# A change to a kernel

A Trainium2 kernel in Tile for eight cores. Each change is traced through the code before it is run; then its result is given, and at the end why.

## The inputs

From the reference program:

~~~python
kernel_name = 'mk_xattn_ffn_d1_seqx_r8_cacaa6'
~~~

The reference program's inputs, by name, type and shape, before any split over the cores:

~~~text
x: bfloat16 [128, 64, 128]
ctx_1024: bfloat16 [128, 64, 128]
L0_xattn_w: bfloat16 [1, 1, 128]
L0_xattn_u: bfloat16 [1, 1, 128]
L0_ffn_Ws1: bfloat16 [128, 512]
L0_ffn_bs1: bfloat16 [512]
L0_ffn_Ws2: bfloat16 [256, 128]
L0_ffn_bs2: bfloat16 [128]
L0_ffn_We1: bfloat16 [12, 128, 768]
L0_ffn_be1: bfloat16 [12, 768]
L0_ffn_We2: bfloat16 [12, 384, 128]
L0_ffn_be2: bfloat16 [12, 128]
L0_ffn_Wr: bfloat16 [128, 12]
L0_ffn_br: bfloat16 [12]
~~~

## The kernel

This version passes the check below.

~~~python
import concourse.tile as tile
from concourse import mybir, bass
from concourse.libnrt import PhysicalAddress, logical_to_physical_core_id
from concourse.replica_groups import get_dma_mask_from_physical
dt = mybir.dt
AF = mybir.ActivationFunctionType
OP = mybir.AluOpType
AX = mybir.AxisListType
F32, BF, FH = dt.float32, dt.bfloat16, dt.float16
E, CAP, TAU, OVF = 12, 256, 1.5, 13
def input_shard_spec():
    s = ("core_a", "core_b", "hbm")
    return {"x": (s, None, None), "ctx_1024": (s, None, None)}
def kernel(tc, ins, outs):
    nc = tc.nc
    V, A, T, G = nc.vector, nc.scalar, nc.tensor, nc.gpsimd
    out = outs[0]
    with (
        tc.tile_pool(name="sb", bufs=1) as sb,
        tc.tile_pool(name="wk", bufs=2) as wk,
        tc.tile_pool(name="pacc", bufs=1, space=bass.MemoryType.PSUM) as pacc,
        tc.tile_pool(name="ps", bufs=6, space=bass.MemoryType.PSUM) as ps,
    ):
        def bank(shape, dtype=F32):
            return ps.tile(shape, dtype, name="bk", tag="bk")
        c_sb = [sb.tile([128, 4, 128], BF, name="c_sb%d" % h) for h in range(2)]
        x_sb = [sb.tile([128, 4, 128], BF, name="x_sb%d" % h) for h in range(2)]
        tokv = lambda t: t.rearrange("b t d -> (b t) d").rearrange("(h p k) d -> h p k d", h=2, k=4)
        wu = sb.tile([128, 2], BF, name="wu")
        nc.scalar.dma_start(wu[:, 0:1], ins["L0_xattn_w"].rearrange("a b c -> c (a b)"))
        nc.scalar.dma_start(c_sb[1][:], tokv(ins["ctx_1024"])[1])
        A.preload_act_table_set("natural_log_exp_and_others")
        nc.sync.dma_start(c_sb[0][:], tokv(ins["ctx_1024"])[0])
        nc.sync.dma_start(x_sb[0][:], tokv(ins["x"])[0])
        nc.sync.dma_start(wu[:, 1:2], ins["L0_xattn_u"].rearrange("a b c -> c (a b)"))
        nc.sync.dma_start(x_sb[1][:], tokv(ins["x"])[1])
        wr = sb.tile([128, E], BF, name="wr")
        nc.sync.dma_start(wr[:], ins["L0_ffn_Wr"][:])
        ws1 = sb.tile([128, 512], BF, name="ws1")
        nc.sync.dma_start(ws1[:], ins["L0_ffn_Ws1"][:])
        ws2 = sb.tile([128, 2, 128], BF, name="ws2")
        nc.sync.dma_start(ws2[:], ins["L0_ffn_Ws2"].rearrange("(p c) d -> p c d", c=2))
        bs1 = sb.tile([128, 2, 2], BF, name="bs1")
        nc.sync.dma_start(bs1[:], ins["L0_ffn_bs1"].rearrange("(a p c) -> p a c", a=2, c=2))
        be1 = sb.tile([E, 768], BF, name="be1")
        nc.sync.dma_start(be1[:], ins["L0_ffn_be1"][:])
        brow = sb.tile([128, 14, 128], BF, name="brow")
        w1 = sb.tile([128, E, 768], BF, name="w1")
        w2 = sb.tile([128, E, 3, 128], BF, name="w2")
        for q in range(4):
            s = slice(3 * q, 3 * q + 3)
            nc.sync.dma_start(w1[:, s, :], ins["L0_ffn_We1"][s].rearrange("e d h -> d e h"))
            nc.sync.dma_start(w2[:, s], ins["L0_ffn_We2"][s].rearrange("e (p c) d -> p e c d", c=3))
        ones = sb.tile([128, 128], BF, name="ones")
        ident = sb.tile([128, 128], BF, name="ident")
        V.memset(ones[:], 1.0)
        G.affine_select(ident[:], ones[:], [[1, 128]], OP.is_equal, 0.0, base=0, channel_multiplier=-1)
        W = sb.tile([128, 9, 128], BF, name="W")
        G.tensor_copy(W[:, 3, :], ident[:])
        G.tensor_copy(W[:, 5, :], ident[:])
        V.memset(brow[:].rearrange("p a b -> p (a b)").bitcast(F32), 0.0)
        onf = sb.tile([128, 256], F32, name="onf")
        V.memset(onf[:], 1.0)
        eps = sb.tile([128, 1], F32, name="eps")
        V.memset(eps[:], 1e-5)
        neg = sb.tile([128, 1], F32, name="neg")
        V.memset(neg[:], -1.0)
        idx = sb.tile([128, 208], dt.uint16, name="idx")
        V.memset(idx[:, 192:208], 0)
        nc.sync.dma_start(brow[0:1, 0:12, :], ins["L0_ffn_be2"][:].unsqueeze(0))
        nc.sync.dma_start(brow[0:1, 13, 0:E], ins["L0_ffn_br"][:].unsqueeze(0))
        nc.sync.dma_start(brow[0:1, 12, :], ins["L0_ffn_bs2"][:].unsqueeze(0))
        c128 = sb.tile([128, 1], F32, name="c128")
        V.memset(c128[:], 128.0)
        U = sb.tile([128, 128], BF, name="U")
        G.affine_select(U[:], ones[:], [[1, 128]], OP.is_gt, 0.0, base=0, channel_multiplier=-1)
        io12 = sb.tile([128, E], F32, name="io12")
        G.iota(io12[:], [[1, E]], base=0, channel_multiplier=0, allow_small_or_imprecise_dtypes=True)
        vals = [sb.tile([128, 2, 8], FH, name="vals%d" % h) for h in range(2)]
        for h in range(2):
            G.iota(vals[h][:, 0, :], [[128, 4], [0, 2]], base=1 + 512 * h, channel_multiplier=1, allow_small_or_imprecise_dtypes=True)
        PE, ACT, DVE = mybir.EngineType.PE, mybir.EngineType.Activation, mybir.EngineType.DVE
        io256 = sb.tile([128, 256, 8], FH, name="io256")
        R = sb.tile([128, 8, 8, 16], FH, name="R")
        iof = sb.tile([128, 640], FH, name="iof")
        flg = sb.tile([128, 2, 4, 2], BF, name="flg")
        late = sb.tile([1, 1], dt.int32, name="late")
        bsc = sb.tile([128, 2, 2], F32, name="bsc")
        def moreconst():
            G.iota(io256[:], [[1, 256], [0, 8]], base=0, channel_multiplier=0, allow_small_or_imprecise_dtypes=True)
            G.tensor_copy(R[:], ident[:].rearrange("p (m q) -> p m q", m=8).unsqueeze(2).to_broadcast([128, 8, 8, 16]))
            G.iota(iof[:], [[1, 640]], base=0, channel_multiplier=0, allow_small_or_imprecise_dtypes=True)
            G.tensor_copy(bsc[:], bs1[:])
        with tc.manual_schedule(engines={PE, ACT, DVE}):
            warm = bank([128, 512])
            ewp = sb.tile([128, 5], F32, name="ewp")
            dk = sb.tile([128, 256], F32, name="dk")
            acc = [pacc.tile([128, 4, 128], F32, name="acc%d" % h) for h in range(2)]
            S = [sb.tile([128, 4, 2, 128], BF, name="S%d" % h) for h in range(2)]
            FF = [sb.tile([128, 258], BF, name="FF%d" % h) for h in range(2)]
            GG = [sb.tile([128, 258], BF, name="GG%d" % h) for h in range(2)]
            xT = [sb.tile([128, 4, 128], BF, name="xT%d" % h) for h in range(2)]
            xTa = sb.tile([128, 8, 128], BF, name="xTa")
            t = {}
            def tl(name, h, shape, dtype=F32):
                t[name, h] = sb.tile(shape, dtype, name="%s_%d" % (name, h))
                return t[name, h]
            def turn(h):
                t["cT", h] = bank([128, 4, 128], BF)
                for b in range(4):
                    T.transpose(t["cT", h][:, b, :], c_sb[h][:, b, :], ident[:])
            def addx(h):
                T.matmul(acc[h][:], ident[:], x_sb[h][:], start=True, stop=False, skip_group_check=True)
            def ek(h):
                A.activation(S[h][:, :, 0, :], t["cT", h][:], AF.Exp)
            def pv(h):
                V.tensor_tensor(S[h][:, :, 1, :], t["cT", h][:], S[h][:, :, 0, :], OP.mult)
            def zs(h):
                z = t["z", h] = bank([128, 2, 256])
                for d in range(2):
                    for b in range(4):
                        T.matmul(z[:, d, :], W[:, b if d == 0 else 3 - b, :], S[h][:, b, :, :], start=(b == 0), stop=(b == 3))
            def scan(h):
                z = t["z", h]
                V.tensor_tensor_scan(FF[h][:, 1:257], dk[:], z[:, 0, :], 0.0, OP.mult, OP.add)
                V.tensor_tensor_scan(GG[h][:, 255::-1], dk[:], z[:, 1, ::-1], 0.0, OP.mult, OP.add)
                V.memset(FF[h][:, 0:256:16], 0.0)
                V.memset(GG[h][:, 16:258:16], 0.0)
            def stat(h, tag, src, bs):
                if ("st" + tag, h) not in t:
                    tl("st" + tag, h, [128, 4, 6])
                    tl("mv" + tag, h, [128, 4, 2])
                for b in bs:
                    V.bn_stats(t["st" + tag, h][:, b, :], src(b))
            def aggr(h, tag):
                for b in range(4):
                    V.bn_aggr(t["mv" + tag, h][:, b, :], t["st" + tag, h][:, b, :])
            def stats1(h, bs=range(4)):
                stat(h, "1", lambda b: x_sb[h][:, b, :], bs)
            def stats2(h, bs=range(4)):
                stat(h, "2", lambda b: t["xb", h][b // 2][:, b % 2, :], bs)
            def rstd(h, tag):
                rs = tl("rs" + tag, h, [128, 4])
                A.activation(rs[:], t["mv" + tag, h][:, :, 1], AF.Ln, bias=eps[:])
                A.activation(rs[:], rs[:], AF.Exp, scale=-0.5)
            def er(h):
                rs, mv = t["rs1", h], t["mv1", h]
                rn, mr = tl("rn", h, [128, 4]), tl("mr", h, [128, 4])
                tl("er", h, [128, 4, 128])
                G.tensor_scalar(rn[:], rs[:], -1.0, None, OP.mult)
                G.tensor_tensor(mr[:], mv[:, :, 0], rs[:], OP.mult)
            def er2(h, bs=range(4)):
                for b in bs:
                    A.activation(t["er", h][:, b, :], x_sb[h][:, b, :], AF.Exp, bias=t["mr", h][:, b:b + 1], scale=t["rn", h][:, b:b + 1])
            def loc(h, s):
                o = t["o%d" % s, h] = bank([128, 4, 128])
                for m in range(4):
                    T.matmul(o[:], S[h][:, m, s, :], W[:, 4 - m:8 - m, :], start=(m == 0), stop=False)
            def car(h, s):
                o = t["o%d" % s, h]
                T.matmul(o[:], FF[h][:, 128 * s:128 * s + 128], W[:, 5:9, :], start=False, stop=False)
                T.matmul(o[:], GG[h][:, 1 + 128 * s:129 + 128 * s], W[:, 0:4, :], start=False, stop=True)
            def den(h, bs=slice(0, 4)):
                if ("d2", h) not in t:
                    tl("d2", h, [128, 4, 128])
                    tl("res", h, [128, 4, 128], BF)
                V.scalar_tensor_tensor(t["d2", h][:, bs], t["er", h][:, bs], 1.0, t["o0", h][:, bs], OP.add, OP.mult)
            def inv(h, bs=slice(0, 4)):
                d2 = t["d2", h]
                A.activation(d2[:, bs], d2[:, bs], AF.Ln)
                A.activation(d2[:, bs], d2[:, bs], AF.Exp, scale=-1.0)
            def res(h, bs=slice(0, 4)):
                V.tensor_tensor(t["res", h][:, bs], t["o1", h][:, bs], t["d2", h][:, bs], OP.mult)
            hi, lo = slice(2, 4), slice(0, 2)
            def addx2(h):
                xb = t["xb", h] = [bank([128, 2, 128]), bank([128, 2, 128])]
                for i, bs in ((1, hi), (0, lo)):
                    T.matmul(xb[i][:], ident[:], x_sb[h][:, bs, :], start=True, stop=False)
            def add(h, bs):
                T.matmul(t["xb", h][bs.start // 2][:], ident[:], t["res", h][:, bs, :], start=False, stop=True)
            def addr(h):
                T.matmul(acc[h][:], ident[:], t["res", h][:], start=False, stop=False, skip_group_check=True)
            def shift(h):
                V.scalar_tensor_tensor(tl("nm", h, [128, 4])[:], t["mv2", h][:, :, 0], -1.0, t["rs2", h][:], OP.mult, OP.mult)
            def apply(h, eng):
                rs, xb, nm = t["rs2", h], t["xb", h], t["nm", h]
                if ("xf", h) not in t:
                    tl("xf", h, [128, 4, 128], BF)
                    t["xp", h] = bank([128, 4, 128], BF)
                for b in (2, 3) if eng is A else (0, 1):
                    xf, rb, nb = t["xf", h][:, b, :], rs[:, b:b + 1], nm[:, b:b + 1]
                    if eng is A:
                        A.activation(xf, xb[1][:, b % 2, :], AF.Identity, bias=nb, scale=rb)
                    else:
                        V.tensor_scalar(xf, xb[0][:, b, :], rb, nb, OP.mult, OP.add)
            def turn2(h):
                for b in (2, 0, 3, 1):
                    T.transpose(t["xp", h][:, b, :], t["xf", h][:, b, :], ident[:])
            def evac(h):
                V.tensor_copy(xT[h][:], t["xp", h][:])
                G.tensor_copy(xTa[:, 4 * h:4 * h + 4, :], xT[h][:])
            def logit(h):
                lp = t["lp", h]
                for b in range(4):
                    T.matmul(lp[:, b, :], xT[h][:, b, :], wr[:], start=False, stop=(b == 3))
            def prelogit(h):
                lp = t["lp", h] = bank([128, 4, E])
                T.matmul(lp[:], ones[:], brow[:, 13:14, 0:E].to_broadcast([128, 4, E]), start=True, stop=False)
            def top(h, bs=range(4)):
                if 0 in bs:
                    tl("m8", h, [128, 4, 8])
                for b in bs:
                    V.max(t["m8", h][:, b, :], t["lp", h][:, b, :])
            def where(h):
                mi = tl("mi", h, [128, 4, 8], dt.uint32)
                for b in range(4):
                    V.max_index(mi[:, b, :], t["m8", h][:, b, :], t["lp", h][:, b, :])
            def onehot(h):
                oh = tl("oh", h, [128, 4, 2, E], BF)
                V.tensor_tensor(oh[:], io12[:].unsqueeze(1).unsqueeze(1).to_broadcast([128, 4, 2, E]), t["mi", h][:, :, 0:2].unsqueeze(3).to_broadcast([128, 4, 2, E]), OP.is_equal)
            def mark(h):
                oh = t["oh", h]
                V.tensor_tensor(tl("mk", h, [128, 4, E], BF)[:], oh[:, :, 0], oh[:, :, 1], OP.add)
            def weights(h):
                m8 = t["m8", h]
                ed = tl("ed", h, [128, 4])
                G.tensor_tensor(ed[:], m8[:, :, 0], m8[:, :, 1], OP.subtract)
                A.activation(ed[:], ed[:], AF.Tanh, scale=0.5 / TAU)
                G.tensor_scalar(vals[h][:, 1, 0::2], ed[:], 0.5, 0.5, OP.mult, OP.add)
                G.tensor_scalar(vals[h][:, 1, 1::2], ed[:], -0.5, 0.5, OP.mult, OP.add)
            def precum():
                cum = t["cum", 1] = bank([128, 5, E])
                for b in range(4):
                    T.matmul(cum[:], ones[:], t["mk", 0][:, b:b + 1, :].to_broadcast([128, 5, E]), start=(b == 0), stop=False)
            def cumul(h):
                mk = t["mk", h]
                if h == 0:
                    t["cum", 0] = bank([128, 5, E])
                cum = t["cum", h]
                T.matmul(cum[:, 0:4, :], U[:], mk[:], start=(h == 0), stop=False)
                for k in (2, 1, 0):
                    n = 4 if h and k == 0 else 3 - k
                    T.matmul(cum[:, k + 1:k + 1 + n, :], ones[:], mk[:, k:k + 1, :].to_broadcast([128, n, E]), start=False, stop=(k == 0))
            def fill():
                sh = tl("sh", 1, [128, E], BF)
                A.activation(sh[:], t["cum", 1][:, 4, :], AF.Relu, bias=c128[:], scale=-1.0)
                T.matmul(t["cum", 1][:, 1:4, :], ident[:], sh[:].unsqueeze(1).to_broadcast([128, 3, E]), start=False, stop=True, skip_group_check=True)
            def payload(h):
                Bm = tl("Bm", h, [128, 2, 8, E], FH)
                G.tensor_tensor(Bm[:], t["oh", h][:].rearrange("p b k e -> p (b k) e").unsqueeze(1).to_broadcast([128, 2, 8, E]), vals[h][:].unsqueeze(3).to_broadcast([128, 2, 8, E]), OP.mult)
            def place(h, step):
                if step == 0:
                    tmp = tl("tmp", h, [128, 4, 2, E])
                    V.tensor_tensor(tmp[:], t["cum", h][:, 0:4, :].unsqueeze(2).to_broadcast([128, 4, 2, E]), t["oh", h][:], OP.mult)
                    return
                qv = tl("qv", h, [128, 4, 2], FH)
                with nc.allow_low_precision("slot positions are integers below 2048"):
                    V.reduce_sum(qv[:], t["tmp", h][:], AX.X)
            def flag(h):
                if h == 0:
                    G.tensor_scalar(flg[:, 0, 0:3], t["qv", 0][:, 0:3], 128.0, None, OP.is_ge)
                    G.tensor_scalar(flg[:, 0, 3:4], t["qv", 0][:, 3:4], 256.0, None, OP.is_ge)
                else:
                    G.tensor_scalar(flg[:, 1], t["qv", 1][:], 256.0, None, OP.is_ge)
            def spread(h, part):
                lo = t["qv", h][:].rearrange("p b k -> p (b k)").unsqueeze(1)
                if part < 2:
                    if part == 0:
                        tl("am", h, [128, 128, 8], FH)
                    s = slice(4 * part, 4 * part + 4)
                    V.tensor_tensor(t["am", h][:, :, s], io256[:, 128 * h:128 * h + 128, 0:4], lo[:, :, s].to_broadcast([128, 128, 4]), OP.is_equal)
                else:
                    am2, o, j = tl("am2", h, [128, 128, 2], FH), 128 - 128 * h, 6 - 6 * h
                    V.tensor_tensor(am2[:], io256[:, o:o + 128, 0:2], lo[:, :, j:j + 2].to_broadcast([128, 128, 2]), OP.is_equal)
            def slots(h, part):
                if part < 2:
                    for j in range(4 * part, 4 * part + 4):
                        T.matmul(tp[:, h, :, :], t["am", h][:, :, j], t["Bm", h][:, :, j, :], start=(h + j == 0), stop=False, skip_group_check=True)
                else:
                    for j in range(2):
                        T.matmul(tp[:, 1 - h, :, :], t["am2", h][:, :, j], t["Bm", h][:, :, 6 - 6 * h + j, :], start=False, stop=(h == 1 and j == 1), skip_group_check=True)
            acts = [[sb.tile([128, 512], BF, name="acts%d%d" % (h, c)) for c in range(2)] for h in range(2)]
            def supg(h, c):
                t["pg", h, c] = bank([128, 512])
                T.matmul(t["pg", h, c][:], ws1[:, 256 + c:512:2], xT[h][:], start=True, stop=True)
            def supa(h, c):
                t["pa", h, c] = bank([128, 512])
                T.matmul(t["pa", h, c][:], ws1[:, c:256:2], xT[h][:], start=True, stop=True)
            def sup(h, c):
                supg(h, c)
                supa(h, c)
            def sact(h, c):
                gl = t["gls", h, c] = sb.tile([128, 512], BF, name="gls%d%d" % (h, c))
                A.activation(gl[:], t["pg", h, c][:], AF.Gelu, bias=bsc[:, 1, c:c + 1])
            def smul(h, c):
                V.scalar_tensor_tensor(acts[h][c][:], t["pa", h, c][:], bsc[:, 0, c:c + 1], t["gls", h, c][:], OP.add, OP.mult)
            def sdown(h):
                T.matmul(acc[h][:], ones[:], brow[:, 12:13, :].to_broadcast([128, 4, 128]), start=False, stop=False, skip_group_check=True)
                for b in range(4):
                    for c in range(2):
                        T.matmul(acc[h][:, b, :], acts[h][c][:, 128 * b:128 * b + 128], ws2[:, c, :], start=False, stop=False, skip_group_check=True)
            bcol = sb.tile([128, 72], F32, name="bcol")
            def bias(cols):
                for i in range(6):
                    o = (i // 3) * 384 + i % 3
                    T.matmul(cols[:, 12 * i:12 * i + 12], be1[:, o:o + 382:3], ident[0:E, 0:E], start=True, stop=True)
            def warmup(to, n):
                for _ in range(n):
                    T.matmul(to, ones[:], ones[:], start=True, stop=True)
            def ews(j, c, k):
                A.activation(ewp[:, j:j + 1], wu[:, c:c + 1], AF.Exp, scale=k)
            def diag(blk, j):
                V.tensor_scalar(W[:, blk, :], ident[:], ewp[:, j:j + 1], None, OP.mult)
            warmup(warm[:, 0:128], 18)
            turn(0)
            for j in range(4):
                ews(j, 0, float(j + 1))
            ek(0)
            for blk, j in ((2, 0), (1, 1), (0, 2)):
                diag(blk, j)
            turn(1)
            stats1(0, (0,))
            pv(0)
            ek(1)
            ews(4, 1, 1.0)
            A.activation(dk[:], onf[:], AF.Copy, scale=ewp[:, 3:4])
            stats1(0, (1,))
            pv(1)
            warmup(warm[:, 0:128], 8)
            zs(0)
            zs(1)
            stats1(0, (2, 3))
            aggr(0, "1")
            rstd(0, "1")
            er(0)
            diag(4, 4)
            V.tensor_copy(W[:, 6:9, :], W[:, 2::-1, :])
            V.memset(dk[:, ::16], 0.0)
            stats1(1)
            aggr(1, "1")
            er2(0)
            rstd(1, "1")
            er(1)
            moreconst()
            loc(0, 0)
            scan(0)
            loc(1, 0)
            scan(1)
            er2(1)
            car(0, 0)
            car(1, 0)
            den(0)
            den(1, hi)
            den(1, lo)
            inv(0)
            loc(0, 1)
            car(0, 1)
            loc(1, 1)
            car(1, 1)
            inv(1, hi)
            inv(1, lo)
            res(0)
            addx2(0)
            add(0, hi)
            add(0, lo)
            addx2(1)
            res(1, hi)
            add(1, hi)
            res(1, lo)
            add(1, lo)
            addx(0)
            addx(1)
            addr(0)
            addr(1)
            stats2(0)
            aggr(0, "2")
            rstd(0, "2")
            stats2(1, (2, 3, 0))
            shift(0)
            stats2(1, (1,))
            apply(0, A)
            prelogit(0)
            aggr(1, "2")
            apply(0, V)
            rstd(1, "2")
            turn2(0)
            shift(1)
            apply(1, A)
            apply(1, V)
            A.preload_act_table_set("gelu_and_others")
            evac(0)
            turn2(1)
            logit(0)
            prelogit(1)
            evac(1)
            top(0)
            where(0)
            logit(1)
            top(1, (0, 1))
            onehot(0)
            top(1, (2, 3))
            mark(0)
            where(1)
            weights(0)
            payload(0)
            cumul(0)
            precum()
            onehot(1)
            place(0, 0)
            mark(1)
            place(0, 1)
            sup(0, 0)
            cumul(1)
            weights(1)
            payload(1)
            fill()
            sact(0, 0)
            sup(0, 1)
            sact(0, 1)
            tp4 = bank([128, 512])
            tp = tp4[:, 0:48].rearrange("p (a b e) -> p a b e", a=2, b=2)
            spread(0, 0)
            spread(0, 2)
            place(1, 0)
            spread(0, 1)
            place(1, 1)
            flag(0)
            flag(1)
            slots(0, 0)
            slots(0, 2)
            slots(0, 1)
            spread(1, 0)
            slots(1, 0)
            spread(1, 2)
            slots(1, 2)
            spread(1, 1)
            slots(1, 1)
            t16 = sb.tile([128, 2, E], FH, name="t16")
            A.activation(t16[:], tp[:, :, 0, :], AF.Relu, bias=neg[:])
            smul(0, 0)
            ip = bank([128, 512])
            supg(1, 0)
            for m in range(8):
                T.matmul(ip[:, 0:192].rearrange("p (e i m) -> p i e m", i=2, m=8)[:, :, :, m], R[:, m, :, :].rearrange("p a q -> p (a q)"), t16[:], start=True, stop=True)
            T.matmul(ip[:, 192:208], ones[:], flg[:].rearrange("p h b k -> p (h b k)"), start=True, stop=True)
            bias(ip[:, 208:280])
            A.activation(idx[:, 0:192], ip[:, 0:192], AF.Copy)
            smul(0, 1)
            tk = sb.tile([128, 2, E], F32, name="tk")
            V.tensor_scalar(tk[:, 0, :], tp[:, 0, 0, :], -1.0, None, OP.add)
            V.tensor_scalar(tk[:, 1, :], tp[:, 1, 0, :], -385.0, None, OP.add)
            tw = sb.tile([128, 2, E], F32, name="tw")
            V.tensor_copy(tw[:], tp[:, :, 1, :])
            V.reduce_max(late[:], ip[0:1, 192:208], AX.X)
            V.tensor_copy(bcol[:], ip[:, 208:280])
            supa(1, 0)
            supg(1, 1)
            supa(1, 1)
            for c in range(2):
                sact(1, c)
                smul(1, c)
            b1 = lambda i, e: bcol[:, 12 * i + e:12 * i + e + 1]
            xflat = xTa[:].rearrange("p b q -> p (b q)")
            def up(e):
                xg = wk.tile([128, 258], BF, name="xg", bufs=3)
                G.indirect_copy(xg[:], xflat, idx[:, 16 * e:16 * e + 17], True)
                act = t["act", e] = wk.tile([128, 3, CAP], BF, name="act", bufs=3)
                for c in range(3):
                    hp = bank([128, 2, CAP])
                    if e + c == 0:
                        warmup(hp[:, 0, 0:128], 6)
                    T.matmul(hp[:, 1, :], w1[:, e, 384 + c:768:3], xg[:, :CAP], start=True, stop=True)
                    T.matmul(hp[:, 0, :], w1[:, e, c:384:3], xg[:, :CAP], start=True, stop=True)
                    gl = wk.tile([128, CAP], BF, name="gl", bufs=4)
                    A.activation(gl[:], hp[:, 1, :], AF.Gelu, bias=b1(3 + c, e))
                    V.scalar_tensor_tensor(act[:, c, :], hp[:, 0, :], b1(c, e), gl[:], OP.add, OP.mult)
            def down(e):
                act = t["act", e]
                yp = bank([128, 2, 128])
                yw = t["yw", e] = wk.tile([128, 2, 128], BF, name="yw", bufs=3)
                for i in range(2):
                    T.matmul(yp[:, i, :], ones[:], brow[:, e, :], start=True, stop=False)
                    for c in range(3):
                        T.matmul(yp[:, i, :], act[:, c, 128 * i:128 * i + 128], w2[:, e, c, :], start=False, stop=(c == 2))
                for i in range(2):
                    A.activation(yw[:, i, :], yp[:, i, :], AF.Copy, scale=tw[:, i, e:e + 1])
            def onto(e):
                for i in range(2):
                    cm = t["cm", e, i] = wk.tile([128, 640], BF, name="cm", bufs=6)
                    V.tensor_scalar(cm[:], iof[:], tk[:, i, e:e + 1], None, OP.is_equal)
            def combine(e):
                for i in range(2):
                    for b in range(5):
                        T.matmul(acc[(3 * i + b) // 4][:, (3 * i + b) % 4, :], t["cm", e, i][:, 128 * b:128 * b + 128], t["yw", e][:, i, :], start=False, stop=(e == E - 1 and i == 1), skip_group_check=True)
            def dense(e, h, wd):
                act = wk.tile([128, 3, 512], BF, name="dact", bufs=1)
                one = lambda ap, i: ap[:, bass.ds(e + i, 1)]
                flat = lambda ap: ap.rearrange("p a c -> p (a c)")
                src = xflat[:, 512 * h:512 * h + 512]
                for c in range(3):
                    g, a = bank([128, 512]), bank([128, 512])
                    T.matmul(g[:], flat(w1[:, bass.ds(e, 1), 384 + c:768:3]), src, start=True, stop=True)
                    T.matmul(a[:], flat(w1[:, bass.ds(e, 1), c:384:3]), src, start=True, stop=True)
                    gl = wk.tile([128, 512], BF, name="dgl", bufs=2)
                    A.activation(gl[:], g[:], AF.Gelu, bias=one(bcol, 12 * (3 + c)))
                    V.scalar_tensor_tensor(act[:, c, :], a[:], one(bcol, 12 * c), gl[:], OP.add, OP.mult)
                y = bank([128, 4, 128])
                yw = wk.tile([128, 4, 128], BF, name="dyw", bufs=1)
                for b in range(4):
                    T.matmul(y[:, b, :], ones[:], flat(brow[:, bass.ds(e, 1), :]), start=True, stop=False)
                    for c in range(3):
                        T.matmul(y[:, b, :], act[:, c, 128 * b:128 * b + 128], flat(w2[:, bass.ds(e, 1), c, :]), start=False, stop=(c == 2))
                for b in range(4):
                    A.activation(yw[:, b, :], y[:, b, :], AF.Copy, scale=one(wd, 12 * (4 * h + b)))
                T.matmul(acc[h][:], ident[:], yw[:], start=False, stop=False, skip_group_check=True)
            def overflow():
                some = nc.values_load(late[0:1, 0:1], min_val=0, max_val=1024)
                with tc.If(some > 0):
                    wd = sb.tile([128, 96], F32, name="wd")
                    md = sb.tile([128, 96], BF, name="md")
                    nd = sb.tile([1, E, 2], dt.int32, name="nd")
                    fd = sb.tile([1, 3, E], F32, name="fd")
                    lim = sb.tile([1, 2], dt.int32, name="lim")
                    dr = sb.tile([128, 2, 8, E], F32, name="dr")
                    cp = bank([128, E, 2, 4])
                    for h in range(2):
                        V.tensor_tensor(dr[:, h], t["Bm", h][:, 1], flg[:, h].rearrange("p b k -> p (b k)").unsqueeze(2).to_broadcast([128, 8, E]), OP.mult)
                    V.tensor_tensor(wd[:].rearrange("p (h b e) -> p h b e", h=2, b=4), dr[:, :, 0:8:2], dr[:, :, 1:8:2], OP.add)
                    V.tensor_scalar(md[:], wd[:], 0.0, None, OP.is_gt)
                    T.matmul(cp[:], ones[:], md[:].rearrange("p (b e) -> p e b", b=8), start=True, stop=True)
                    V.reduce_sum(fd[:, 0, :], cp[0:1].rearrange("p e h b -> p e (h b)"), AX.X)
                    with nc.allow_low_precision("counts and expert numbers are small integers"):
                        V.reduce_sum(nd[:], cp[0:1], AX.X)
                        V.tensor_scalar(fd[:, 0, :], fd[:, 0, :], 0.0, None, OP.is_gt)
                        V.scalar_tensor_tensor(fd[:, 1, :], io12[0:1], 1.0, fd[:, 0, :], OP.add, OP.mult)
                        V.scalar_tensor_tensor(fd[:, 2, :], io12[0:1], -float(E), fd[:, 0, :], OP.add, OP.mult)
                        V.reduce_max(lim[:, 1:2], fd[:, 1, :], AX.X)
                        V.tensor_reduce(fd[:, 0, 0:1], fd[:, 2, :], AX.X, OP.min)
                        V.tensor_scalar(lim[:, 0:1], fd[:, 0, 0:1], float(E), None, OP.add)
                    first = nc.values_load(lim[0:1, 0:1], min_val=0, max_val=E - 1)
                    last = nc.values_load(lim[0:1, 1:2], min_val=0, max_val=E)
                    with tc.For_i(first, last, 1) as e:
                        for h in (1, 0):
                            n = nc.values_load(nd[0:1, bass.ds(e, 1), h], (PE, ACT, DVE), min_val=0, max_val=512)
                            with tc.If(n > 0):
                                dense(e, h, wd)
            for e in range(E + 2):
                if e == OVF:
                    overflow()
                if e < E:
                    up(e)
                if 1 <= e <= E:
                    onto(e - 1)
                if e < 2:
                    sdown(e)
                if 1 <= e <= E:
                    down(e - 1)
                if e >= 2:
                    combine(e - 2)
        o = sb.tile([128, 2, 512], BF, name="o")
        A.activation(o[:, 0, :], acc[0][:].rearrange("p b d -> p (b d)"), AF.Copy)
        V.tensor_copy(o[:, 1, :], acc[1][:].rearrange("p b d -> p (b d)"))
        every = [sb.tile([128, 2, 512], BF, name="every%d" % q) for q in range(7)]
        outv = out.rearrange("b t d -> (b t) d").rearrange("(r h p k) d -> r p h (k d)", r=8, h=2, p=128)
        with tc.collective(replica_groups=[list(range(8))], shared_outs=[t[:] for t in every], sems=7) as cc:
            for arm in tc.SwitchCoreId([mybir.EngineType.Pool, mybir.EngineType.SP]):
                r = arm.logical % 8
                here = arm.pa.phys
                cores = [logical_to_physical_core_id(arm.logical - r + q, arm.node_id_4) for q in range(8)]
                if r == 0:
                    cc.wait_entry_barrier(synchronizes=[t[:] for t in every])
                    nc.sync.dma_start(outv[0], o[:])
                    for q in (1, 3, 5, 4, 7, 2, 6):
                        inc = bin(get_dma_mask_from_physical(cores[q], here)).count("1")
                        cc.wait_inc(cc.sems[q - 1], inc, acquire=[every[q - 1][:]])
                        nc.sync.dma_start(outv[q], every[q - 1][:])
                else:
                    to = PhysicalAddress.from_phys(cores[0], node_id=arm.node_id_4)
                    cc.remote_dma(every[r - 1][:], o[:], remote_sem=cc.sems[r - 1],
                                  pid=to.pnc, routing_id=to.rid, dma_engine_mask=get_dma_mask_from_physical(here, cores[0]))
~~~

## The check

Each version is built for the chip and then run in the instruction-level simulator with its race detector on. The run must end, and the outputs must be finite and agree with the reference within bounds. A version can fail by a data race, a semaphore race, a deadlock, NaN or inf, wrong values, a read of memory that it has not written, or a refusal by the build. The simulator fills memory that was never written with NaN and refuses most reads of bytes that still belong to an earlier tile. Tile gives a tile its slot at its first write; tiles of one tag take their slots in the order in which the code first writes them, while other ready work may be reordered; a deadlock over slots is found when the kernel is built.

## Change 1, to the kernel above

~~~diff
--- before.py
+++ after.py
@@ -7,7 +7,7 @@
 OP = mybir.AluOpType
 AX = mybir.AxisListType
 F32, BF, FH = dt.float32, dt.bfloat16, dt.float16
-E, CAP, TAU, OVF = 12, 256, 1.5, 13
+E, CAP, TAU = 12, 256, 1.5
 def input_shard_spec():
     s = ("core_a", "core_b", "hbm")
     return {"x": (s, None, None), "ctx_1024": (s, None, None)}
@@ -443,7 +443,6 @@
             for m in range(8):
                 T.matmul(ip[:, 0:192].rearrange("p (e i m) -> p i e m", i=2, m=8)[:, :, :, m], R[:, m, :, :].rearrange("p a q -> p (a q)"), t16[:], start=True, stop=True)
             T.matmul(ip[:, 192:208], ones[:], flg[:].rearrange("p h b k -> p (h b k)"), start=True, stop=True)
-            bias(ip[:, 208:280])
             A.activation(idx[:, 0:192], ip[:, 0:192], AF.Copy)
             smul(0, 1)
             tk = sb.tile([128, 2, E], F32, name="tk")
@@ -452,18 +451,20 @@
             tw = sb.tile([128, 2, E], F32, name="tw")
             V.tensor_copy(tw[:], tp[:, :, 1, :])
             V.reduce_max(late[:], ip[0:1, 192:208], AX.X)
+            supa(1, 0)
+            bias(ip[:, 208:280])
             V.tensor_copy(bcol[:], ip[:, 208:280])
-            supa(1, 0)
             supg(1, 1)
             supa(1, 1)
             for c in range(2):
                 sact(1, c)
-                smul(1, c)
             b1 = lambda i, e: bcol[:, 12 * i + e:12 * i + e + 1]
             xflat = xTa[:].rearrange("p b q -> p (b q)")
+            def gather(e):
+                xg = t["xg", e] = wk.tile([128, 258], BF, name="xg", bufs=3)
+                G.indirect_copy(xg[:], xflat, idx[:, 16 * e:16 * e + 17], True)
             def up(e):
-                xg = wk.tile([128, 258], BF, name="xg", bufs=3)
-                G.indirect_copy(xg[:], xflat, idx[:, 16 * e:16 * e + 17], True)
+                xg = t["xg", e]
                 act = t["act", e] = wk.tile([128, 3, CAP], BF, name="act", bufs=3)
                 for c in range(3):
                     hp = bank([128, 2, CAP])
@@ -492,19 +493,18 @@
                 for i in range(2):
                     for b in range(5):
                         T.matmul(acc[(3 * i + b) // 4][:, (3 * i + b) % 4, :], t["cm", e, i][:, 128 * b:128 * b + 128], t["yw", e][:, i, :], start=False, stop=(e == E - 1 and i == 1), skip_group_check=True)
-            def dense(e, h, wd):
+            def dense(e, h, wd, g, a):
                 act = wk.tile([128, 3, 512], BF, name="dact", bufs=1)
                 one = lambda ap, i: ap[:, bass.ds(e + i, 1)]
                 flat = lambda ap: ap.rearrange("p a c -> p (a c)")
                 src = xflat[:, 512 * h:512 * h + 512]
                 for c in range(3):
-                    g, a = bank([128, 512]), bank([128, 512])
                     T.matmul(g[:], flat(w1[:, bass.ds(e, 1), 384 + c:768:3]), src, start=True, stop=True)
                     T.matmul(a[:], flat(w1[:, bass.ds(e, 1), c:384:3]), src, start=True, stop=True)
                     gl = wk.tile([128, 512], BF, name="dgl", bufs=2)
                     A.activation(gl[:], g[:], AF.Gelu, bias=one(bcol, 12 * (3 + c)))
                     V.scalar_tensor_tensor(act[:, c, :], a[:], one(bcol, 12 * c), gl[:], OP.add, OP.mult)
-                y = bank([128, 4, 128])
+                y = g[:].rearrange("p (b d) -> p b d", b=4)
                 yw = wk.tile([128, 4, 128], BF, name="dyw", bufs=1)
                 for b in range(4):
                     T.matmul(y[:, b, :], ones[:], flat(brow[:, bass.ds(e, 1), :]), start=True, stop=False)
@@ -522,12 +522,13 @@
                     fd = sb.tile([1, 3, E], F32, name="fd")
                     lim = sb.tile([1, 2], dt.int32, name="lim")
                     dr = sb.tile([128, 2, 8, E], F32, name="dr")
-                    cp = bank([128, E, 2, 4])
+                    pg, pa = bank([128, 512]), bank([128, 512])
+                    cp = pg[:, 0:96].rearrange("p (e h b) -> p e h b", e=E, h=2)
                     for h in range(2):
                         V.tensor_tensor(dr[:, h], t["Bm", h][:, 1], flg[:, h].rearrange("p b k -> p (b k)").unsqueeze(2).to_broadcast([128, 8, E]), OP.mult)
                     V.tensor_tensor(wd[:].rearrange("p (h b e) -> p h b e", h=2, b=4), dr[:, :, 0:8:2], dr[:, :, 1:8:2], OP.add)
                     V.tensor_scalar(md[:], wd[:], 0.0, None, OP.is_gt)
-                    T.matmul(cp[:], ones[:], md[:].rearrange("p (b e) -> p e b", b=8), start=True, stop=True)
+                    T.matmul(cp, ones[:], md[:].rearrange("p (b e) -> p e b", b=8), start=True, stop=True)
                     V.reduce_sum(fd[:, 0, :], cp[0:1].rearrange("p e h b -> p e (h b)"), AX.X)
                     with nc.allow_low_precision("counts and expert numbers are small integers"):
                         V.reduce_sum(nd[:], cp[0:1], AX.X)
@@ -543,12 +544,17 @@
                         for h in (1, 0):
                             n = nc.values_load(nd[0:1, bass.ds(e, 1), h], (PE, ACT, DVE), min_val=0, max_val=512)
                             with tc.If(n > 0):
-                                dense(e, h, wd)
+                                dense(e, h, wd, pg, pa)
+            gather(0)
+            gather(1)
+            overflow()
+            smul(1, 0)
+            smul(1, 1)
             for e in range(E + 2):
-                if e == OVF:
-                    overflow()
                 if e < E:
                     up(e)
+                if e < E - 2:
+                    gather(e + 2)
                 if 1 <= e <= E:
                     onto(e - 1)
                 if e < 2:
~~~

### Trace

1. Hunks in the diff's order.
 - The constant `OVF` goes.
 - `bias(ip[:, 208:280])` moves from after the `flg` matmul to after `supa(1, 0)`; this touches bank `ip` and `bcol`.
 - The two `smul(1, c)` leave the `sact` loop.
 - `gather(e)` is split from `up(e)`: tag `xg`, bufs=3, and `t["xg", e]`.
 - `dense` takes banks `g, a` and makes `y` a view of `g`.
 - `overflow` makes `pg, pa`, and `cp` becomes a view of `pg[:, 0:96]`.
 - `overflow()` moves from trip 13 to before the expert loop. `gather(0)` and `gather(1)` precede it, `smul(1, 0)` and `smul(1, 1)` follow it, and `gather(e + 2)` follows `up(e)`.

2. `OVF`: its one use was `if e == OVF`, which is removed. No name is left undefined.

3. Does the late `bias` destroy columns 0:208 of `ip`? Its six matmuls use `start=True` on columns 208 to 279. The Trainium skill's PSUM page says `first_mm` clears bits over the bank, not data, so earlier columns keep their values. The readers of those columns, `A.activation(idx[:, 0:192], ip[:, 0:192], ...)` and `V.reduce_max(late[:], ip[0:1, 192:208], AX.X)`, come before `bias` in program order. A PE write beside an ACT or DVE read of one bank would collide, but Tile serializes two engines on one bank of one tensor, so PE waits for both reads. `V.tensor_copy(bcol[:], ip[:, 208:280])` still follows its writer.

4. Can that wait close a cycle? PE runs `supa(1, 0)`, then `bias`. `bias` waits for ACT's `idx` copy and for DVE's `reduce_max`. DVE ahead of it has `smul(0, 1)`, the `tk` writes and the `tw` copy, which need `pa01`, `gls01` and `tp`, all issued earlier on PE and ACT. Nothing there needs `pa10` or later. No cycle.

5. Slots of `bk`, six banks. First writes run `pg00, pa00, pg01, pa01, tp4, pg10, ip, pa10, pg11, pa11`, then overflow's `pg` and `pa`, then `hp`.
 - At `pa10`: possible holders are `pg01`, `pa01`, `tp4`, `pg10` and `ip`; `pg00` and `pa00` have ended at `sact(0, 0)` and `smul(0, 0)`. `pa10` is the sixth at most.
 - `pg11` and `pa11` can take the slots of `pg01` (ended at `sact(0, 1)`) and `pa01` (ended at `smul(0, 1)`). Neither end waits on anything later.
 - At overflow: `pa10` and `pa11` are held until the moved `smul`s. `tp4` ends at the `tw` copy, `ip` at the `bcol` copy, `pg10` and `pg11` at `sact(1, 0)` and `sact(1, 1)`. Four banks come free and two are asked for.
 - At `up(0)`: `hp` is first written after overflow; at least two banks are free even with `pa10` and `pa11` held, and DVE meets both `smul`s before any work of `up(0)`. No slot deadlock.

6. Does holding only two banks break `dense`? For c = 0, PE writes `g` and `a`; ACT reads `g` into `gl`; DVE reads `a` and `gl` into `act`. At c = 1 PE rewrites `g` after ACT's read and `a` after DVE's, which Tile's dependencies provide. After c = 2, `y[:, b, :]` writes into `g`. The last `Gelu` read of `g` precedes, and the matmuls need `act`, which needs that `gl`. Each `b` opens with `start=True` and closes after its three `c` terms before the next `b` opens, so a cleared bit never meets an unfinished group. ACT then reads `y` into `yw`, before h = 0 or the next trip rewrites `g`. Closed.

7. Is `pa` read unwritten on some branch? It is first written inside `tc.If(n > 0)` for h = 1 and used again for h = 0. Each `dense` writes all 512 columns of `a` before reading, so skipping h = 1 leaves h = 0 intact. Its slot is taken in a nested block and used in a sibling block; how the builder places that release is not printed. No other new `bk` tile appears before the loop ends.

8. Shapes: `pg[:, 0:96]` is 12 × 2 × 4 = 96 columns, so `cp` keeps [128, 12, 2, 4]; the right operand is [128, 12, 8], also 96. `cp[0:1]` and its rearrange work on an AP. `y` is 4 × 128 = 512 columns, one bank. DVE inputs of the reductions are a single PSUM tensor. Legal.

9. Are overflow's inputs ready this early? `late` is written by `reduce_max`; `flg` by `flag(0)` and `flag(1)`; `t["Bm", h]` by both `payload`s; `bcol` by the copy; `xTa` by both `evac`s; `w1`, `w2` and `brow` by DMAs. The weights may be in flight now, whereas at trip 13 all had been consumed; Tile tracks those DMA writes as dependencies of the dense matmuls, and later `up` and `down` have their own. Whether waits inside an untaken branch are credited afterwards is builder behaviour not printed.

10. Does early accumulation into `acc` get lost? `addx` opened each bank with `start=True` over 512 columns; `addr`, `dense`, `sdown` and `combine` all use `start=False`. No later `first_mm` touches those banks, so the order of additions changes only rounding.

11. Gathers. `gather(0)`, `gather(1)` write slots 0 and 1. Trip 0: `up(0)` reads xg0, then `gather(2)` takes slot 2. Trip 1: `up(1)`, then `gather(3)` needs xg0, whose readers are the `up(0)` matmuls, already issued. Trip 5: `gather(7)` needs xg4, read in trip 4. Trip 9: `gather(11)`; trips 10 and 11 gather nothing, and `up(10)`, `up(11)` find `t["xg", 10]`, `t["xg", 11]`. Every key is set before use, and no gather waits on a later `up`. `idx[:, 16 * e:16 * e + 17]` ends at 193 for e = 11, inside 208 and covered by the memset of 192:208.

12. Moved `smul(1, c)`: `pa` and `gls` have separate tiles per c, so delay overwrites nothing. `acts[1]` is written before `sdown(1)` in trip 1. DVE order is overflow, `smul(1, 0)`, `smul(1, 1)`, then the expert work; PE's `sdown(1)` waits only on earlier DVE work.

13. Weighing: no broken order, slot cycle, shape or value was found. The riskiest new access is `y` written into `g`, closed by `act` depending on the last `gl`. Next is `pa` first written in a nested block, where each `dense` rewrites it before reading. What remains is builder handling of control flow with weight DMAs and gathers pending. The forecast is a pass.

Verdict before the run: it passes the check (chance of passing: 82 in 100).

### Result

The version passed the check.

## Why change 1 passed

A near version deadlocked:

~~~text
concourse.bass_interp.DeadlockException: Deadlock detected!
Tile bk_626 (needed by I-619, BassTileConditionalBlock from kernel.py::519) is waiting for a slot of tag 'bk' (without tag= or offset=, a tile's tag is its name) of pool 'ps' (bufs=6); only 2 of that tag's slots are held (by bk_591, bk_595), but this control-flow block can't start until as many are free as its body uses.
Tile xg_853 (needed by I-854, InstIndirectCopy from kernel.py::465) is waiting for a slot of tag 'xg' (without tag= or offset=, a tile's tag is its name) of pool 'wk' (bufs=3); all of that tag's slots are held by xg_601, xg_603, xg_823.
[cut]
~~~

From that version to this one (the hunks that bear on the fault; 2 others are left out):

~~~diff
--- before.py
+++ after.py
@@ -494,5 +494,5 @@
                     for b in range(5):
                         T.matmul(acc[(3 * i + b) // 4][:, (3 * i + b) % 4, :], t["cm", e, i][:, 128 * b:128 * b + 128], t["yw", e][:, i, :], start=False, stop=(e == E - 1 and i == 1), skip_group_check=True)
-            def dense(e, h, wd):
+            def dense(e, h, wd, g, a):
                 act = wk.tile([128, 3, 512], BF, name="dact", bufs=1)
                 one = lambda ap, i: ap[:, bass.ds(e + i, 1)]
@@ -500,5 +500,4 @@
                 src = xflat[:, 512 * h:512 * h + 512]
                 for c in range(3):
-                    g, a = bank([128, 512]), bank([128, 512])
                     T.matmul(g[:], flat(w1[:, bass.ds(e, 1), 384 + c:768:3]), src, start=True, stop=True)
                     T.matmul(a[:], flat(w1[:, bass.ds(e, 1), c:384:3]), src, start=True, stop=True)
@@ -506,5 +505,5 @@
                     A.activation(gl[:], g[:], AF.Gelu, bias=one(bcol, 12 * (3 + c)))
                     V.scalar_tensor_tensor(act[:, c, :], a[:], one(bcol, 12 * c), gl[:], OP.add, OP.mult)
-                y = bank([128, 4, 128])
+                y = g[:].rearrange("p (b d) -> p b d", b=4)
                 yw = wk.tile([128, 4, 128], BF, name="dyw", bufs=1)
                 for b in range(4):
@@ -524,10 +523,11 @@
                     lim = sb.tile([1, 2], dt.int32, name="lim")
                     dr = sb.tile([128, 2, 8, E], F32, name="dr")
-                    cp = bank([128, E, 2, 4])
+                    pg, pa = bank([128, 512]), bank([128, 512])
+                    cp = pg[:, 0:96].rearrange("p (e h b) -> p e h b", e=E, h=2)
                     for h in range(2):
                         V.tensor_tensor(dr[:, h], t["Bm", h][:, 1], flg[:, h].rearrange("p b k -> p (b k)").unsqueeze(2).to_broadcast([128, 8, E]), OP.mult)
                     V.tensor_tensor(wd[:].rearrange("p (h b e) -> p h b e", h=2, b=4), dr[:, :, 0:8:2], dr[:, :, 1:8:2], OP.add)
                     V.tensor_scalar(md[:], wd[:], 0.0, None, OP.is_gt)
-                    T.matmul(cp[:], ones[:], md[:].rearrange("p (b e) -> p e b", b=8), start=True, stop=True)
+                    T.matmul(cp, ones[:], md[:].rearrange("p (b e) -> p e b", b=8), start=True, stop=True)
                     V.reduce_sum(fd[:, 0, :], cp[0:1].rearrange("p e h b -> p e (h b)"), AX.X)
                     with nc.allow_low_precision("counts and expert numbers are small integers"):
@@ -545,5 +545,5 @@
                             n = nc.values_load(nd[0:1, bass.ds(e, 1), h], (PE, ACT, DVE), min_val=0, max_val=512)
                             with tc.If(n > 0):
-                                dense(e, h, wd)
+                                dense(e, h, wd, pg, pa)
             gather(0)
             gather(1)
~~~

The riskiest place is the slot demand of `overflow()`, which now runs ahead of `smul(1, 0)` and `smul(1, 1)`. Those two read `pa` for `c` = 0 and 1, so two of the six `bk` banks stay held across the whole `tc.If(some > 0)` block, and four can be free.

The deciding rule comes from the message: a control-flow block "can't start until as many are free as its body uses".

In the near version the body calls `bank` for `cp`, and `dense`, traced for two values of `h`, makes six `g`/`a` tiles and one `y` each: 15 calls, which reuse slots, since the kernel before change 1 built with this body and six banks. The message says "only 2 of that tag's slots are held (by bk_591, bk_595)", so four free were too few. It prints no demand figure; the pair is likely the two `pa` tiles. The `smul`s that free them follow the block, so it never starts. The `xg_853` wait is likely a consequence: later `up` calls cannot run to release `xg`.

This version has `pg, pa = bank([128, 512]), bank([128, 512])`, with `cp` and `y` as views of the first, so the body asks for two. The kernel before change 1 also had the hungry body, but called it at trip 13, after both `smul`s and every `down`, with no `bk` bank still owed to a later reader.

On a chip. No chip run of this version is shown, and a pass in the simulator leaves that open.

The trace in hindsight. The forecast was right. Step 5 decided it: "Four banks come free and two are asked for". The message for the near version likewise counts two held slots. One detail is false: step 6, repeated in step 13, says that the matmuls into `y` need `act`, but the opening one of each `b` reads only `ones` and `brow`. What holds it behind the last `Gelu` read of `g` is Tile's dependency on the tile that `y` now shares with `g`. Step 5 counted correctly but did not state that the block must have its whole demand free at entry; the message supplies that. Step 13 ranked `y` written into `g` as the riskiest access, while the near run shows it was the bank count. Steps 7 and 9 left builder handling of nested blocks and pending DMAs open; the pass settles that this version builds and passes. Whether the run entered the overflow branch is not shown.

To carry over. When a conditional block moves ahead of instructions that release pool slots, count the slots held across it and compare the rest with the number of slots its body uses for tiles first written in it, nested blocks included, because the block starts only when that many are free.
